# A change to a kernel

A Trainium2 kernel in raw Bass. Each change is traced through the code before it is run; then its result is given, and at the end why.

## The inputs

From the reference program:

~~~python
kernel_name = 'mk_gnn_ffn_d2_gnn_r32_17fb08'
~~~

The reference program's inputs, by name, type and shape:

~~~text
x: float32 [3125, 256]
src: int32 [50000]
dst: int32 [50000]
edge_type_64: int32 [50000]
L0_gnn_W: float32 [256, 256]
L0_gnn_a_src: float32 [8, 32]
L0_gnn_a_dst: float32 [8, 32]
L0_gnn_bias: float32 [256]
L0_ffn_Wr: float32 [256, 8]
L0_ffn_br: float32 [8]
L0_ffn_W1: float32 [8, 256, 512]
L0_ffn_b1: float32 [8, 512]
L0_ffn_W2: float32 [8, 512, 256]
L0_ffn_b2: float32 [8, 256]
L0_ffn_gamma: float32 [256]
L0_ffn_beta: float32 [256]
L1_gnn_query_emb: float32 [256]
L1_gnn_Wq: float32 [256, 256]
L1_gnn_bq: float32 [256]
L1_gnn_Wk: float32 [256, 256]
L1_gnn_bk: float32 [256]
L1_gnn_Wv: float32 [256, 256]
L1_gnn_bv: float32 [256]
L1_gnn_rel_w: float32 [64, 64]
L1_gnn_Wo: float32 [256, 256]
L1_gnn_bo: float32 [256]
L1_gnn_gamma: float32 [256]
L1_gnn_beta: float32 [256]
L1_ffn_router_w: float32 [32, 256]
L1_ffn_router_b: float32 [32]
L1_ffn_W1: float32 [32, 256, 64]
L1_ffn_b1: float32 [32, 64]
L1_ffn_W2: float32 [32, 64, 256]
L1_ffn_b2: float32 [32, 256]
~~~

## The kernel

This version passes the check below. Parts that the changes do not touch are left out, as marked.

~~~python
from contextlib import ExitStack
import numpy as np
import concourse.bass as bass
from concourse import mybir
F32 = mybir.dt.float32
BF16 = mybir.dt.bfloat16
I32 = mybir.dt.int32
U32 = mybir.dt.uint32
ALU = mybir.AluOpType
ACT = mybir.ActivationFunctionType
AX_X = mybir.AxisListType.X
P = 128
N = 3125
E = 50000
D = 256
# ... lines 16 to 23 left out
BATCH = 16
STEPS = -(-(TILES + WIN - 1) // (2 * BATCH)) * 2 * BATCH
SC = 4
SP = STEPS // SC
NEG = -1e30
BANK = 512
UNR = 5
# ... lines 31 to 35 left out
H0, F0 = 8, 32
R0 = D + H0
H1, F1 = 4, 64
LONG = 2 * BATCH
# ... lines 40 to 42 left out
class Chain:
    def __init__(self, eng, sem, count=0):
        self.eng, self.sem, self.count, self.at = eng, sem, count, None
    def enter(self, i, per, trips, first=0):
        self.entered, self.per, self.trips = self.count, per, trips
        self.at = None if isinstance(i, int) else self.count + (i * per if not first else i * per - first * per)
# ... lines 49 to 54 left out
    def inc(self, ins):
        ins.then_inc(self.sem, 1)
        self.count += 1
    def wait(self):
        self.eng.wait_ge(self.sem, self.value())
    def link(self, ins):
        self.inc(ins)
        self.wait()
# ... lines 63 to 66 left out
def wait(eng, sem, value):
    if not isinstance(value, int) or value > 0:
        eng.wait_ge(sem, value)
# ... lines 70 to 78 left out
def allocate(ctx, nc, k):
    def dram(name, shape, dt):
        return nc.dram_tensor(name, shape, dt).ap()
    def sb(name, shape, dt=F32):
        return ctx.enter_context(nc.sbuf_tensor(name, shape, dt))
    k.dve_steps = ctx.enter_context(nc.semaphore("dve_steps"))
    k.ln_var = ctx.enter_context(nc.semaphore("ln_var"))
    k.ln_std = ctx.enter_context(nc.semaphore("ln_std"))
    k.ln_rounds = 0
    k.loads_in = ctx.enter_context(nc.semaphore("loads_in"))
# ... lines 89 to 98 stand in the diff
    k.kv_rows = dram("kv_rows", [NPAD, R1], F32)
    k.xin1_rows = dram("xin1_rows", [NPAD, D], F32)
    k.x_rows = dram("x_rows", [NPAD, D], F32)
    slots = WIN + 31
    k.sorted_rows = dram("sorted_rows", [slots * P, COMB], F32)
    k.ident = sb("ident", [P, P])
    k.iota_row = sb("iota_row", [P, P])
# ... lines 106 to 109 left out
    k.rel_col = sb("rel_col", [P, STEPS])
    k.src_col = sb("src_col", [P, STEPS], I32)
    k.win_row = sb("win_row", [1, STEPS + BATCH], I32)
    k.joined = sb("joined", [8, 3, STEPS + BATCH])
# ... lines 114 to 122 left out
class Norm:
    def __init__(self, ctx, nc, k, name, turn=0, turns=1):
        self.stats = ctx.enter_context(nc.sbuf_tensor(name + "_stats", [P, UNR, 6], F32))
        self.mv = ctx.enter_context(nc.sbuf_tensor(name + "_mv", [P, UNR, 2], F32))
# ... lines 127 to 129 left out
        self.before, self.turns = k.ln_rounds + turn + 1, turns
# ... lines 131 to 134 left out
    def on_vector(self, v, c, i, x_of):
# ... lines 136 to 140 left out
        for j in range(UNR):
            ins = v.bn_aggr(self.mv[:, j, :], self.stats[:, j, :])
            if j < UNR - 1:
                c.inc(ins)
        ins.then_inc(self.var_ready, 1)
# ... lines 146 to 152 left out
def prepare_and_project(nc, k, a):
    with ExitStack() as ctx:
        def sb(name, shape, dt=F32):
            return ctx.enter_context(nc.sbuf_tensor(name, shape, dt))
        def ps(name, shape):
            return ctx.enter_context(nc.psum_tensor(name, shape, F32))
        def sem(name):
            return ctx.enter_context(nc.semaphore(name))
# ... lines 161 to 163 left out
        count = sb("count", [TP, TC])
# ... lines 165 to 169 left out
        iota_s = sb("iota_s", [TP, STEPS])
        hit = sb("hit", [TP, TC, STEPS])
        hit2 = sb("hit2", [TP, STEPS])
# ... lines 173 to 179 stand in the diff
        rel = sb("rel", [SP, SC, P])
# ... lines 181 to 188 stand in the diff
        w0 = sb("w0", [P, DC, D])
        a_col = sb("a0_col", [P, 2, DC])
        amask = sb("amask", [P, DC, H0])
        ablk = sb("ablk", [P, DC, 2, H0])
        wx = sb("wx0", [P, DC, RW])
        ad = sb("ad0f", [P, WIN, H0])
        ad_r = sb("ad0r", [P, WIN, H0])
# ... lines 196 to 198 left out
        norm = Norm(ctx, nc, k, "ln0")
        ps_a = ps("ps_a", [P, BANK])
        ps_b = ps("ps_b", [P, BANK])
# ... lines 202 to 207 stand in the diff
        kept = sem("edges_kept")
# ... lines 209 to 215 stand in the diff
        normed = sem("normed0")
        turned = sem("turned0")
        xt_ready = sem("xt0_ready")
# ... lines 219 to 222 left out
        marks = {}
# ... lines 224 to 229 left out
        def _(v):
# ... lines 231 to 239 left out
            def tiles_of_steps():
                v.wait_ge(ready, SHAPED)
                v.wait_ge(pe_done, 1)
# ... lines 243 to 274 left out
            def windows_of_steps():
                v.wait_ge(pe_done, 2)
                pv = ps_b[0:SP, 0:2 * SC].rearrange("p (c j) -> p c j", j=2)
                c.inc(v.tensor_copy(tile_i[:, :], pv[:, :, 0]))
# ... lines 279 to 294 stand in the diff
                marks["rows"] = c.count
                c.inc(v.tensor_copy(rel_b[:, :, :], rel[:, :, :]))
                c.inc(v.tensor_copy(typ_b[:, :, :], rows_f[:, :, 2, :]))
                c.link(v.memset(cut[:, :, :], 0.0))
                c.link(v.tensor_tensor(cut[:, :, 1:P], rows_f[:, :, 0, 1:P], rows_f[:, :, 0, 0:P - 1], ALU.not_equal))
                c.link(v.tensor_scalar(cut[:, :, 1:P], cut[:, :, 1:P], NEG, None, ALU.mult))
                marks["stores"] = c.count
            def columns_of_steps():
# ... lines 303 to 314 stand in the diff
                c.link(v.tensor_scalar(k.joined[:, :, :], k.joined[:, :, :], NEG, None, ALU.mult))
            def split_destinations(first, last):
                v.wait_ge(h_ready, last)
                at = slice(first, last)
# ... lines 319 to 339 left out
        def _(pool):
# ... lines 341 to 349 left out
            pool.memset(k.ident[:, :], 0.0).then_inc(ready, 1)
# ... lines 351 to 393 left out
            pool.wait_ge(k.dve_steps, marks["tile"])
# ... lines 395 to 400 left out
        def _(act):
# ... lines 402 to 411 left out
            act.copy(wx[:, :, 0:D], ps_w[:, :, :]).then_inc(wxr, 1)
# ... lines 413 to 424 left out
        def _(pe):
            pe.wait_ge(ready, SHAPED)
            pe.wait_ge(k.dve_steps, marks["count"])
            pe.matmul(ps_a[0:TP, 0:TC], tril[:, :], count[:, :], start=True, stop=True)
            pe.matmul(ps_a[0:TP, 8:8 + TC], k.ones[0:TP, 0:TP], count[:, :], start=True, stop=True
                      ).then_inc(pe_done, 1)
# ... lines 431 to 435 left out
            pe.wait_ge(k.dve_steps, marks["hit"])
# ... lines 437 to 442 left out
            pe.transpose(ps_b[:, 48:48 + H1], k.hselT4[:, :], k.ident[0:H1, 0:H1]).then_inc(pe_done, 1)
            pe.wait_ge(k.dve_steps, marks["ablk"])
# ... lines 445 to 462 left out
            def columns():
                pe.wait_ge(k.dve_steps, marks["rows"])
                for sc in range(SC):
                    pe.transpose(ps_a[:, sc * SP:(sc + 1) * SP], rel[:, sc, :], k.ident[0:SP, 0:SP])
# ... lines 467 to 475 stand in the diff
                    pe.wait_ge(wxr, 2)
                if w:
                    multiply(w - 1)
        @block.sync
        def _(sp):
            def store_rows(r):
                for lo, hi in LOTS:
                    first, last = r * UNR + lo, r * UNR + hi
# ... lines 484 to 493 stand in the diff
                             v[0:CL * TP * P].rearrange("(c p e) -> p c e", c=CL, e=P)).then_inc(loaded, 16)
                sp.dma_start(tiles[0:96, CL, j, :],
                             v[CL * TP * P:FULL * P].rearrange("(p e) -> p e", e=P)).then_inc(loaded, 16)
            sp.wait_ge(ready, 3)
            for j, name in enumerate(("dst", "src", "edge_type_64")):
# ... lines 499 to 501 left out
            for j, name in enumerate(("L0_gnn_a_src", "L0_gnn_a_dst")):
# ... lines 503 to 508 left out
                lo, hi = r * UNR, min((r + 1) * UNR, WIN - 1)
                sp.dma_start(k.x[:, lo:hi, :], a["x"][lo * P:hi * P, :].rearrange("(w p) d -> p w d", p=P)
                             ).then_inc(x_in[r], 16)
            sp.dma_start(k.x[0:LAST, WIN - 1, :], a["x"][(WIN - 1) * P:N, :]).then_inc(x_in[WROUNDS - 1], 16)
# ... lines 513 to 544 stand in the diff
GROUPS = BATCH // GROUP
BATCHES = STEPS // BATCH
QP = 2
PAIRS = BATCH // QP
def edges_first(nc, k, a, ctx, accs):
    H, F, PH = H0, F0, BATCH * H0
    n = "e0_"
    def sb(name, shape, dt=F32):
        return ctx.enter_context(nc.sbuf_tensor(n + name, shape, dt))
    def ps(name, shape):
        return ctx.enter_context(nc.psum_tensor(n + name, shape, F32))
    def sem(name):
        return ctx.enter_context(nc.semaphore(n + name))
    R = 3
# ... lines 559 to 562 left out
    cut = [sb(f"cut{b}", [PH, P + 4]) for b in ring]
    to_dst = [sb(f"to_dst{b}", [P, BATCH * P], BF16) for b in ring]
    of_dst = [sb(f"of_dst{q}", [P, GROUP, P]) for q in range(GROUPS)]
    sc = sb("scores", [P, BATCH, H])
# ... lines 567 to 572 left out
    run = sb("run", [H, STEPS + 1])
    back = sb("back", [H, BATCH + 1])
    ctxt = sb("ctxt", [H, 2, BATCH])
# ... lines 576 to 582 left out
    fac = sb("fac", [P, H])
# ... lines 584 to 587 left out
    ps_t = ps("turned", [P, BANK])
    A = 2 * P
    ps_tip = ps_t[0:H, A:A + 2 * BATCH]
# ... lines 591 to 597 stand in the diff
    distances = sem("distances")
    looked = sem("looked")
    scored = sem("scored")
# ... lines 601 to 606 left out
    ctx_back = sem("ctx_back")
    diff_ready = sem("diff_ready")
    prob_ready = sem("prob_ready")
# ... lines 610 to 621 stand in the diff
    def wait_kept(eng, m):
        if m >= 0:
            eng.wait_ge(kept[m % 2], PER_BATCH * (m // 2 + 1))
    block = ctx.enter_context(nc.Block())
    def windows(eng, name):
        sets = []
        def load(m):
            regs = [eng.alloc_register(f"{n}{name}{len(sets)}_{s}") for s in range(BATCH)]
            sets.append(regs)
            eng.load(regs, k.win_row[0:1, m * BATCH:(m + 1) * BATCH])
            return [eng.snap(r, donate=True, min_val=0, max_val=WIN - 1) for r in regs]
        return load
    @block.sync
    def _(sp):
        def load_rel(m):
# ... lines 637 to 644 stand in the diff
            for q in range(GROUPS):
                sp.wait_ge(hot_ready, m * GROUPS + q + 1)
                at = m * BATCH + q * GROUP
                sp.dma_start(k.step_of[:, at:at + GROUP, :], of_dst[q][:, :, :]).then_inc(kept[m % 2], 16)
# ... lines 649 to 651 left out
        sp.dma_start(bias[:, :], a["L0_gnn_bias"].partition_broadcast(P)).then_inc(bias_in, 16)
        for m in range(BATCHES):
            if m + R < BATCHES:
                sp.wait_ge(diff_ready, m + 1)
                load_rel(m + R)
                load_cut(m + R)
            keep_one_hots(m)
        for m in (BATCHES - 2, BATCHES - 1):
# ... lines 660 to 675 stand in the diff
        def scores(m):
            b = m % R
            v.wait_ge(looked, m + 1)
            v.wait_ge(rows_in[b], 16 * BATCH * (m // R + 1))
            c.link(v.tensor_reduce(sc[:, :, :], look.rearrange("p s j h -> p s h j"), AX_X, ALU.add))
            c.link(v.tensor_tensor(sc[:, :, :], sc[:, :, :], g[b][:, :, D:D + H], ALU.add))
            v.scalar_tensor_tensor(out=sc2[:, :, :], in0=sc[:, :, :], scalar=0.2, in1=sc[:, :, :],
                                   op0=ALU.mult, op1=ALU.max).then_inc(scored, 1)
# ... lines 684 to 687 left out
        def step_maxima(m):
            v.wait_ge(sc_turned, m + 1)
            v.wait_ge(steps_in[m % R], 32 * (m // R + 1))
            scans(m % R, NEG, NEG)
            v.tensor_scalar(tip[0:PH, 0, :], k.mask8[:, :], fwd[:, P - 1:P], None, ALU.mult)
            v.tensor_scalar(tip[0:PH, 1, :], k.mask8[:, :], bwd[:, 0:1], None, ALU.mult).then_inc(tips, 1)
        def across_steps(m):
            lo = m * BATCH
            v.wait_ge(tips_by_head, m + 1)
            c.inc(v.tensor_tensor_scan(run[:, lo + 1:lo + BATCH + 1], k.joined[0:H, 1, lo:lo + BATCH],
                                       ps_tip[:, 0:BATCH], run[:, lo:lo + 1], ALU.add, ALU.max))
            c.link(v.tensor_tensor_scan(back[:, BATCH - 1::-1], k.joined[0:H, 2, lo:lo + BATCH][:, ::-1],
                                        ps_tip[:, 2 * BATCH - 1:BATCH - 1:-1], NEG, ALU.add, ALU.max))
            c.inc(v.tensor_tensor(ctxt[:, 0, :], run[:, lo:lo + BATCH], k.joined[0:H, 0, lo:lo + BATCH], ALU.add))
            c.link(v.tensor_tensor(ctxt[:, 1, :], back[:, 1:BATCH + 1], k.joined[0:H, 0, lo + 1:lo + BATCH + 1],
                                   ALU.add))
            c.link(v.tensor_tensor(new_max[:, :], back[:, 0:1], ctxt[:, 0, 0:1], ALU.max))
            v.tensor_scalar(fall[:, :], ctxt[:, 0, 0:1], new_max[:, 0:1], -80.0, ALU.subtract, ALU.max
                            ).then_inc(fall_ready, 1)
            v.tensor_scalar(node0[:, :], k.iota_row[0:H, :], rel[m % R][0:H, 0:1], None, ALU.is_equal)
        def factors(m):
            v.wait_ge(factor_ready, m + 1)
            v.scalar_tensor_tensor(out=diag[:, :], in0=k.ident[0:H, 0:H], scalar=factor[:, 0:1],
                                   in1=k.ident[0:H, 0:H], op0=ALU.mult, op1=ALU.subtract).then_inc(ctx_ready, 1)
        def differences(m, w=None, adds=()):
            v.wait_ge(ctx_back, m + 1)
            c.inc(v.tensor_tensor(ini2[:, :, :], ps_ctx.rearrange("p (j s) -> p j s", j=2),
                                  k.mask8[:, :].unsqueeze(1).to_broadcast([PH, 2, BATCH]), ALU.mult))
            add(m - 1, adds[0:1], w)
            c.wait()
            c.inc(v.tensor_copy(fac[:, :], ps_fac))
            c.inc(v.tensor_reduce(ini[:, :], ini2[:, :, :], AX_X, ALU.add))
            add(m - 1, adds[1:2], w)
            c.wait()
            scans(m % R, ini[:, 0:1], ini[:, 1:2])
            add(m - 1, adds[2:3], w)
            c.link(v.tensor_tensor(fwd[:, :], fwd[:, :], bwd[:, :], ALU.max))
            v.tensor_tensor(diff[:, :], ps_t[0:PH, 0:P], fwd[:, :], ALU.subtract).then_inc(diff_ready, 1)
        def rescale(m, w):
            wait(v, added, m * BATCH)
            for acc in accs:
                sums = acc[:, w[0], D:R0]
                vals = acc[:, w[0], 0:D].rearrange("p (h f) -> p h f", h=H)
                c.inc(v.scalar_tensor_tensor(out=sums, in0=fac[:, :], scalar=1.0, in1=sums,
                                             op0=ALU.add, op1=ALU.mult))
                c.inc(v.scalar_tensor_tensor(out=vals, in0=fac[:, :].unsqueeze(2).to_broadcast([P, H, F]), scalar=1.0,
                                             in1=vals, op0=ALU.add, op1=ALU.mult))
            c.wait()
# ... lines 736 to 747 stand in the diff
            steps = slice(lo, lo + GROUP // 2)
            vals = g[m % R][:, steps, 0:D].rearrange("p s (h f) -> p s h f", h=H)
# ... lines 750 to 756 stand in the diff
                v.wait_ge(summed, t + 1)
                wait(v, added, t + 1 - len(accs))
                acc = accs[s % len(accs)]
                v.tensor_tensor(acc[:, w[s], :], acc[:, w[s], :], psm[t % NB], ALU.add).then_inc(added, 1)
        def add_bias(r):
            at = slice(r * UNR, (r + 1) * UNR)
            v.wait_ge(bias_in, all_bias_in)
# ... lines 764 to 770 stand in the diff
        step_maxima(0)
# ... lines 772 to 778 stand in the diff
            rescale(m, w)
            values(m, 0, 0)
            values(m, 0, 1)
            step_maxima(m + 1)
            hot(m, 1)
            values(m, 1, 0)
            values(m, 1, 1)
            across_steps(m + 1)
            add(m, [0], w)
            hot(m, 2)
            add(m, [1], w)
            values(m, 2, 0)
# ... lines 791 to 813 stand in the diff
            if m >= BATCHES:
                return
            act.wait_ge(steps_in[m % R], 32 * (m // R + 1))
            wait_kept(act, m - R)
            act.activation(to_dst[m % R][:, :], rel[m % R][:, :], ACT.Abs, scale=-1.0, bias=k.iota_col[:, 0:1]
                           ).then_inc(distances, 1)
            act.wait_ge(distances, m + 1)
            act.activation(to_dst[m % R][:, :], to_dst[m % R][:, :], ACT.Relu, scale=-1.0, bias=k.ones[:, 0:1]
                           ).then_inc(masks_ready, 1)
        def values(m, steps):
            for s in steps:
                row = g[m % R][:, s, :]
                for h in range(H):
                    x = row[:, h * F:(h + 1) * F]
                    ins = act.activation(x, x, ACT.Copy, scale=row[:, D + h:D + h + 1])
            if steps[-1] == BATCH - 1:
                ins.then_inc(msg_ready, 1)
# ... lines 831 to 833 left out
        def probabilities(m):
# ... lines 835 to 837 left out
            act.copy(g[m % R][:, :, D:D + H],
                     ps_p.rearrange("p (s h) -> p s h", h=H)).then_inc(prob_in_rows, 1)
# ... lines 840 to 843 left out
        for m in range(LAST_BATCH):
            masks(m + 2)
            act.wait_ge(prob_in_rows, m + 1)
# ... lines 847 to 850 left out
        act.wait_ge(prob_in_rows, BATCHES)
        values(LAST_BATCH, range(12, 16))
    @block.tensor
    def _(pe):
        load_windows = windows(pe, "pe_w")
# ... lines 856 to 866 left out
        def turn_scores(m):
            pe.wait_ge(scored, m + 1)
            wait(pe, prob_in_rows, m)
# ... lines 870 to 875 left out
        def turn_context(m):
            pe.wait_ge(ctx_ready, m + 1)
            pe.matmul(ps_ctx, k.hselT8[:, :], ctxt[:, :, :].rearrange("h j s -> h (j s)"), start=True, stop=True)
            pe.matmul(ps_fac, node0[:, :], diag[:, :], start=True, stop=True).then_inc(ctx_back, 1)
        def turn_probabilities(m):
            pe.wait_ge(prob_ready, m + 1)
            pe.transpose(ps_p, prob[:, :], k.ident[:, :]).then_inc(prob_turned, 1)
        def sums(m, steps):
            for s in steps:
# ... lines 885 to 890 stand in the diff
                pe.matmul(psm[t % NB], of_dst[q][:, s % GROUP, :], g[m % R][:, s, :], start=True, stop=True
                          ).then_inc(summed, 1)
        look_up(0, load_windows(0), range(BATCH))
# ... lines 894 to 897 left out
        look_up(1, load_windows(1), range(BATCH))
# ... lines 899 to 912 left out
        pe.wait_ge(prob_in_rows, BATCHES)
        sums(LAST_BATCH, range(BATCH))
def edges_second(nc, k, ctx, acc):
    H, F = H1, F1
    LOTS2 = STEPS // LONG
    PAIRS2 = LONG // QP
    CHUNK = 8
    CHUNKS = STEPS // CHUNK
    CHUNK_PAIRS = CHUNK // QP
    FIRST_SUM = 12
    plo = D - H
    n = "e1_"
    def sb(name, shape, dt=F32):
        return ctx.enter_context(nc.sbuf_tensor(n + name, shape, dt))
    def ps(name, shape):
        return ctx.enter_context(nc.psum_tensor(n + name, shape, F32))
    def sem(name):
        return ctx.enter_context(nc.semaphore(n + name))
# ... lines 931 to 950 left out
    cut = [sb(f"cut{b}", [P, P + 4]) for b in two]
    of_dst = [sb(f"of_dst{q}", [P, GROUP, P]) for q in range(GROUPS)]
# ... lines 953 to 958 left out
    run = sb("run", [H, STEPS + 1])
    back = sb("back", [H, LONG + 1])
    ctxt = sb("ctxt", [H, 2, LONG])
# ... lines 962 to 968 left out
    fac = sb("fac", [P, H])
    MW = H + D
# ... lines 971 to 998 left out
    cut_in = sem("cut_in")
    hot_in = [sem(f"hot_in{q}") for q in range(GROUPS)]
# ... lines 1001 to 1014 left out
    prob_in_rows = sem("prob_in_rows")
    msg_ready = {"act": sem("msg_ready"), "pool": sem("msg_by_pool")}
# ... lines 1017 to 1031 left out
    def message_by_tensor(eng, t):
        row = rows_at(t, 1)[:, 0, :]
        vals = row[:, D:2 * D].rearrange("p (h f) -> p h f", h=H)
        return eng.tensor_tensor(vals, vals, row[:, plo:plo + H].unsqueeze(2).to_broadcast([P, H, F]), ALU.mult)
    @block.sync
    def _(sp):
        def load_labels(h):
# ... lines 1039 to 1042 left out
            for half in two:
                steps = slice((h + half) * CHUNK, (h + half + 1) * CHUNK)
# ... lines 1045 to 1048 left out
            if h * CHUNK % LONG == 0:
                wait(sp, summed, m * LONG - 2 * LONG)
                sp.dma_start(node0[m % 2][:, :], k.step_of[0, m * LONG, :].partition_broadcast(H)
                             ).then_inc(labels_in[b], 16)
        def load_hots(g):
            wait(sp, summed, (g - GROUPS + 1) * GROUP)
            sp.dma_start(of_dst[g % GROUPS][:, :, :], k.step_of[:, g * GROUP:(g + 1) * GROUP, :]
# ... lines 1056 to 1063 stand in the diff
            load_cut(m)
        for g in range(GROUPS):
            load_hots(g)
        def slot_of_labels(h):
            return (h - 1) * CHUNK_PAIRS - PAIRS2 - 2
        def slot_of_hots(g):
            return ((g - GROUPS + 1) * GROUP + FIRST_SUM - 2) // QP
        h, g = 2, GROUPS
# ... lines 1072 to 1089 left out
    def _(pool):
        load_windows = windows(pool, "pool_win")
# ... lines 1092 to 1111 left out
        for t in range(STEPS - SLOTS2, STEPS):
# ... lines 1113 to 1120 left out
            if message_of[t] == "pool":
                pool.wait_ge(prob_in_rows, t // LONG + 1)
                message_by_tensor(pool, t).then_inc(msg_ready["pool"], 1)
    @block.vector
    def _(v):
        c = k.chain_on(v)
        load_windows = windows(v, "dve_win")
        def masks(h):
            v.wait_ge(*labels_of(h))
            typ = to_typ[h // 2 % 2]
            v.tensor_scalar(typ[:, :], typ[:, :], typ_no[:, 0:1], None, ALU.is_equal).then_inc(masks_ready, 1)
# ... lines 1132 to 1139 left out
        def score_multiply(m, q):
            v.wait_ge(k.dve_steps, with_relation[m * PAIRS2 + q])
# ... lines 1142 to 1155 left out
        def ends_of_steps(m, made):
            v.wait_ge(k.dve_steps, made)
            v.tensor_scalar(tip[:, 0, :], k.mask4[:, :], fwd[:, P - 1:P], None, ALU.mult)
            v.tensor_scalar(tip[:, 1, :], k.mask4[:, :], bwd[:, 0:1], None, ALU.mult).then_inc(tips, 1)
        def across_steps(m):
            lo = m * LONG
            v.wait_ge(by_head, 2 * m + 1)
            c.inc(v.tensor_tensor_scan(run[:, lo + 1:lo + LONG + 1], k.joined[0:H, 1, lo:lo + LONG],
                                       ps_tip[:, 0:LONG], run[:, lo:lo + 1], ALU.add, ALU.max))
            c.inc(v.tensor_tensor_scan(back[:, LONG - 1::-1], k.joined[0:H, 2, lo:lo + LONG][:, ::-1],
                                       ps_tip[:, 2 * LONG - 1:LONG - 1:-1], NEG, ALU.add, ALU.max))
            return c.count
        def context_rows(m, made):
            lo = m * LONG
            v.wait_ge(k.dve_steps, made)
# ... lines 1171 to 1173 left out
        def newest_maximum(m):
            v.wait_ge(k.dve_steps, contexts_made[m])
            c.inc(v.tensor_tensor(new_max[:, :], back[:, 0:1], ctxt[:, 0, 0:1], ALU.max))
            return c.count
        def fall_of_maximum(m, made):
            v.wait_ge(k.dve_steps, made)
            v.tensor_scalar(fall[:, :], ctxt[:, 0, 0:1], new_max[:, 0:1], -80.0, ALU.subtract, ALU.max
                            ).then_inc(by_vector, 1)
        def factors(m):
            v.wait_ge(factor_ready, m)
            v.scalar_tensor_tensor(out=diag[:, :], in0=k.ident[0:H, 0:H], scalar=factor[:, 0:1],
                                   in1=k.ident[0:H, 0:H], op0=ALU.mult, op1=ALU.subtract).then_inc(by_vector, 1)
# ... lines 1186 to 1190 left out
        def reduce_contexts(made):
            v.wait_ge(k.dve_steps, made)
            c.inc(v.tensor_reduce(ini[:, :], ini2[:, :, :], AX_X, ALU.add))
            return c.count
        def maxima(made):
            v.wait_ge(k.dve_steps, made)
            c.inc(v.tensor_tensor(fwd[:, :], fwd[:, :], bwd[:, :], ALU.max))
            return c.count
        def differences(made):
            v.wait_ge(k.dve_steps, made)
            v.tensor_tensor(diff[:, :], ps_t[:, 0:P], fwd[:, :], ALU.subtract).then_inc(diff_ready, 1)
        def rescale(m, w):
            wait(v, added, m * LONG)
            sums = acc[:, w, 0:H]
            vals = acc[:, w, H:MW].rearrange("p (h f) -> p h f", h=H)
            c.inc(v.scalar_tensor_tensor(out=sums, in0=fac[:, :], scalar=1.0, in1=sums, op0=ALU.add, op1=ALU.mult))
            c.inc(v.scalar_tensor_tensor(out=vals, in0=fac[:, :].unsqueeze(2).to_broadcast([P, H, F]), scalar=1.0,
                                         in1=vals, op0=ALU.add, op1=ALU.mult))
            c.wait()
        def add(t, w):
            if t < 0 or t in pool_no:
                return
            v.wait_ge(summed, t + 1)
            if t % LONG == LONG - 2 and t + 2 < STEPS:
                c.inc(v.tensor_copy(fac[:, :], bank[t % NB][:, FAC:FAC + H]))
            wait(v, added, t)
            v.tensor_tensor(acc[:, w[t % 8], :], acc[:, w[t % 8], :], psm[t % NB], ALU.add).then_inc(added, 1)
# ... lines 1218 to 1231 left out
        for m in range(LOTS2):
            more = m + 1 < LOTS2
            for q in range(PAIRS2):
                first = m * LONG + 2 * q - FIRST_SUM
                if more:
                    score_add(m + 1, q)
                if q == 1:
                    v.wait_ge(transposed, 2 * m + 1)
                    v.wait_ge(cut_in, 16 * max(m + 1, 2))
# ... lines 1241 to 1266 left out
                elif q == 3:
                    v.wait_ge(k.dve_steps, made)
                    made = scans(m, ini[:, 0:1], ini[:, 1:2])
                if first == m * LONG and m:
                    v.wait_ge(k.dve_steps, c.count)
# ... lines 1272 to 1285 left out
    def _(act):
        def message(t):
            if message_of[t] != "act":
                return
            row = rows_at(t, 1)[:, 0, :]
            for h in range(H):
                x = row[:, D + h * F:D + (h + 1) * F]
                ins = act.activation(x, x, ACT.Copy, scale=row[:, plo + h:plo + h + 1])
            ins.then_inc(msg_ready["act"], 1)
# ... lines 1295 to 1297 left out
        def probabilities(m):
# ... lines 1299 to 1304 left out
            for lo, hi in pieces(m):
                t = m * LONG + lo
                ins = act.copy(rows_at(t, hi - lo)[:, :, plo:plo + H], turned[:, lo:hi, :])
            ins.then_inc(prob_in_rows, 1)
# ... lines 1309 to 1316 left out
        for m in range(LOTS2):
            probabilities(m)
            act.wait_ge(prob_in_rows, m + 1)
# ... lines 1320 to 1327 left out
    def _(pe):
        load_windows = windows(pe, "pe_win")
        def look(m, q):
# ... lines 1331 to 1336 left out
            if pair >= 2:
                pe.wait_ge(k.dve_steps, with_relation[pair - 2])
# ... lines 1339 to 1351 left out
        def turn_scores(m):
            pe.wait_ge(scored, (m + 1) * PAIRS2)
            wait(pe, prob_in_rows, m)
# ... lines 1355 to 1360 left out
        def turn_context(m):
            pe.wait_ge(k.dve_steps, contexts_made[m])
            pe.matmul(ps_ctx, k.hselT4[:, :], ctxt[:, :, :].rearrange("h j s -> h (j s)"), start=True, stop=True
                      ).then_inc(by_head, 1)
        def turn_probabilities(m):
            pe.wait_ge(prob_ready, m + 1)
            pe.transpose(ps_t[:, P:2 * P], prob[:, :], k.ident[:, :]).then_inc(transposed, 1)
        def add_up(t):
# ... lines 1369 to 1372 left out
            if s % GROUP == 0:
                g = t // GROUP
                pe.wait_ge(hot_in[g % GROUPS], 16 * (g // GROUPS + 1))
# ... lines 1376 to 1388 left out
        for m in range(LOTS2):
            for q in range(PAIRS2):
                first = m * LONG + 2 * q - FIRST_SUM
# ... lines 1392 to 1408 left out
def mix_first(nc, k, a):
    with ExitStack() as ctx:
        def sb(name, shape, dt=F32):
            return ctx.enter_context(nc.sbuf_tensor(name, shape, dt))
        def sem(name):
            return ctx.enter_context(nc.semaphore(name))
# ... lines 1415 to 1421 left out
        ps_t = [ctx.enter_context(nc.psum_tensor(f"ps1_t{i}", [P, BANK], F32)) for i in range(TB)]
# ... lines 1423 to 1431 left out
        def _(sp):
            sp.dma_start(k.wr[:, :, :], a["L0_ffn_Wr"].rearrange("(c p) e -> p c e", p=P)).then_inc(k.loads_in, 16)
            sp.dma_start(k.br[:, :], a["L0_ffn_br"].unsqueeze(0)).then_inc(k.loads_in, 16)
        @block.vector
        def _(v):
# ... lines 1437 to 1446 left out
            for r in range(WROUNDS):
                b, at = r % 2, slice(r * UNR, (r + 1) * UNR)
                vals = k.acc0[:, at, 0:D]
# ... lines 1450 to 1453 left out
                v.wait_ge(k.dve_steps, summed)
# ... lines 1455 to 1458 left out
                v.wait_ge(k.dve_steps, bounded)
# ... lines 1460 to 1469 left out
                for j in range(UNR):
                    ins = v.bn_aggr(k.mv1[:, r * UNR + j, :], stats[b][:, j, :])
                    if j < UNR - 1:
                        c.inc(ins)
                ins.then_inc(k.ln_var, 1)
# ... lines 1475 to 1481 left out
        def _(act):
# ... lines 1483 to 1491 left out
            for r in range(WROUNDS):
# ... lines 1493 to 1495 left out
                act.wait_ge(k.dve_steps, shifted[r])
# ... lines 1497 to 1520 left out
def route_first(nc, k, a):
    with ExitStack() as ctx:
        def sb(name, shape, dt=F32):
            return ctx.enter_context(nc.sbuf_tensor(name, shape, dt))
        def sem(name):
            return ctx.enter_context(nc.semaphore(name))
# ... lines 1527 to 1529 left out
        one = sb("one", [1, 8])
        idx_u = sb("idx_u", [1, 8], U32)
        tw = sb("tw", [1, TOP])
        ps = ctx.enter_context(nc.psum_tensor("ps_route", [P, BANK], F32))
# ... lines 1534 to 1536 left out
        pe_done = sem("route_pe")
        picked = sem("picked")
        block = ctx.enter_context(nc.Block())
        marks = {}
# ... lines 1541 to 1602 left out
def feed_first(nc, k, a):
    with ExitStack() as ctx:
        def sb(name, shape, dt=F32):
            return ctx.enter_context(nc.sbuf_tensor(name, shape, dt))
        def sem(name):
            return ctx.enter_context(nc.semaphore(name))
# ... lines 1609 to 1629 left out
        ps_b = ctx.enter_context(nc.psum_tensor("ps2_b", [P, BANK], F32))
# ... lines 1631 to 1667 left out
        def _(pe):
            for i in range(WROUNDS):
                for t in range(UP):
                    ef, half = t // 2, t % 2
# ... lines 1672 to 1693 left out
        def _(act):
            for i in range(WROUNDS):
                for t in range(UP):
                    ef, half = t // 2, t % 2
# ... lines 1698 to 1712 left out
        def _(v):
# ... lines 1714 to 1718 left out
            def statistics(stats, mv_of, x_of):
# ... lines 1720 to 1722 left out
                for j in range(UNR):
                    ins = v.bn_aggr(mv_of[:, j, :], stats[:, j, :])
# ... lines 1725 to 1791 left out
def feed_forward_tensors(ctx, nc, k):
    def sb(name, shape, dt=F32):
        return ctx.enter_context(nc.sbuf_tensor(name, shape, dt))
# ... lines 1795 to 1808 left out
def project_second(nc, k, a):
    with ExitStack() as ctx:
        def sb(name, shape, dt=F32):
            return ctx.enter_context(nc.sbuf_tensor(name, shape, dt))
        def sem(name):
            return ctx.enter_context(nc.semaphore(name))
        def bank(name):
            return ctx.enter_context(nc.psum_tensor(name, [P, BANK], F32))
# ... lines 1817 to 1878 left out
        def _(sp):
# ... lines 1880 to 1882 left out
            for r in range(WROUNDS):
                first = r * UNR
# ... lines 1885 to 1899 left out
        def _(v):
            c = k.chain_on(v)
            def statistics():
# ... lines 1903 to 1905 left out
                for j in range(LATE):
                    ins = v.bn_aggr(mv[:, j, :], stats[:, j, :])
# ... lines 1908 to 1944 left out
        def _(act):
            def take(i):
                act.wait_ge(turned, i + 1)
                wait(act, mm_done, i + 1 - UNR)
                for c in range(DC):
                    ins = act.activation(xt[:, i % UNR, c, :], ps_t[i % 2][:, c * P:(c + 1) * P], ACT.Identity,
# ... lines 1951 to 1998 left out
def mix_second(nc, k, a):
    with ExitStack() as ctx:
        def sb(name, shape, dt=F32):
            return ctx.enter_context(nc.sbuf_tensor(name, shape, dt))
        def sem(name):
            return ctx.enter_context(nc.semaphore(name))
        def bank(name):
            return ctx.enter_context(nc.psum_tensor(name, [P, BANK], F32))
# ... lines 2007 to 2082 left out
        def _(v):
            c = k.chain_on(v)
            def message(r):
# ... lines 2086 to 2089 left out
                vals = val[b][:, 0:n, :].rearrange("p w (h f) -> p w h f", h=H1)
# ... lines 2091 to 2098 left out
            def statistics(which, r, of):
# ... lines 2100 to 2103 left out
                for w in range(lo, hi):
                    ins = v.bn_aggr(mv[:, which, w, :], stats[:, which, w - lo, :])
# ... lines 2106 to 2244 left out
def place(nc, k, a):
    with ExitStack() as ctx:
        def sb(name, shape, dt=F32):
            return ctx.enter_context(nc.sbuf_tensor("place_" + name, shape, dt))
        def sem(name):
            return ctx.enter_context(nc.semaphore(name))
        before = sb("before", [P, P])
# ... lines 2252 to 2254 left out
        hot = sb("hot", [P, WIN, E1])
        count = sb("count", [P, E1, WIN])
        run = sb("run", [P, E1, WIN])
# ... lines 2258 to 2265 left out
        ps_b = [ctx.enter_context(nc.psum_tensor(f"ps6_b{i}", [P, BANK], F32)) for i in range(2)]
# ... lines 2267 to 2273 left out
        marks = {}
# ... lines 2275 to 2350 left out
        def sb(name, shape, dt=F32):
            return ctx.enter_context(nc.sbuf_tensor(name, shape, dt))
        def sem(name):
            return ctx.enter_context(nc.semaphore(name))
# ... lines 2355 to 2489 left out
        def sb(on, name, shape, dt=F32):
            return on.enter_context(nc.sbuf_tensor(name, shape, dt))
# ... lines 2492 to 2552 left out
~~~

## The check

Each version is built for the chip and then run in the instruction-level simulator with its race detector on. The run must end, and the outputs must be finite and agree with the reference within bounds. A version can fail by a data race, a semaphore race, a deadlock, NaN or inf, wrong values, a read of memory that it has not written, or a refusal by the build. The simulator fills memory that was never written with NaN and refuses most reads of bytes that still belong to an earlier tile.

## Change 1, to the kernel above

~~~diff
--- before.py
+++ after.py
@@ -89,10 +89,7 @@
     k.edge_rows = dram("edge_rows", [TROWS, 3 * P], I32)
     k.step_rel = dram("step_rel", [STEPS + BATCH, P], BF16)
     k.step_typ = dram("step_typ", [STEPS + BATCH, P], BF16)
-    k.step_cut8 = dram("step_cut8", [STEPS, H0, P + 4], F32)
-    k.step_cut4 = dram("step_cut4", [STEPS, H1, P + 4], F32)
-    k.step_ends = dram("step_ends", [2, STEPS], F32)
-    k.step_win = dram("step_win", [1, STEPS], I32)
+    k.step_cut = dram("step_cut", [STEPS, P + 4], F32)
     k.step_to = dram("step_to", [P, STEPS * P], BF16)
     k.step_of = dram("step_of", [P, STEPS, P], F32)
     k.h_rows = dram("h_rows", [NPAD, R0], F32)
@@ -173,7 +170,6 @@
         step_no = sb("step_no", [SP, SC])
         tile_i = sb("tile_i", [SP, SC], I32)
         win_f = sb("win_f", [SP, SC])
-        win_i = sb("win_i", [SP, SC], I32)
         win_x = sb("win_x", [SP, SC])
         rows = sb("rows", [SP, SC, 3, P], I32)
         rows_f = sb("rows_f", [SP, SC, 3, P])
@@ -181,8 +177,8 @@
         rel_b = sb("rel_b", [SP, SC, P], BF16)
         typ_b = sb("typ_b", [SP, SC, P], BF16)
         cut = sb("cut", [SP, SC, P + 4])
-        ends_f = sb("ends_f", [SP, 2, SC])
-        ends_r = sb("ends_r", [8, 2, STEPS])
+        ends_f = sb("ends_f", [SP, 2, SC, 8])
+        ends_r = sb("ends_r", [8, STEPS])
         single = sb("single", [8, STEPS])
         RW = D + 2 * H0
         XN = 2 * UNR
@@ -202,6 +198,7 @@
         ps_t = [ps(f"ps0_t{i}", [P, BANK])[:, 0:D].rearrange("p (c n) -> p c n", c=DC) for i in range(2)]
         ps_h = [ps(f"ps0_h{i}", [P, BANK])[:, 0:RW] for i in range(2)]
         ps_w = ps("ps0_w", [P, 2, D])
+        wins = ps_w.rearrange("p c f -> p (c f)")[0:1, 0:STEPS]
         ps_v = ps("ps0_a", [P, BANK])[:, 0:DC * 2 * H0].rearrange("p (c j) -> p c j", c=DC)
         ready = sem("pool_consts")
         loaded, all_loaded = k.loads_in, k.expect_loads(9)
@@ -209,7 +206,6 @@
         pe_done = sem("prep_pe")
         gathered = sem("rows_gathered")
         stored = sem("prep_stored")
-        reread = sem("ends_reread")
         x_in = [sem(f"x_in{r}") for r in range(WROUNDS)]
         wt = sem("w0_transposed")
         wxr = sem("wx0_ready")
@@ -279,16 +275,15 @@
                 marks["tile"] = c.count
                 c.link(v.tensor_tensor(win_f[:, :], step_no[:, :], pv[:, :, 1], ALU.add))
                 c.link(v.tensor_scalar(win_f[:, :], win_f[:, :], float(WIN - 1), None, ALU.min))
-                c.link(v.tensor_copy(win_i[:, :], win_f[:, :]))
                 c.link(v.tensor_scalar(win_x[:, :], win_f[:, :], float(P), None, ALU.mult))
                 c.inc(v.tensor_copy(k.hsel8[:, :], ps_b[:, 32:32 + H0]))
                 c.inc(v.tensor_copy(k.hsel4[:, :], ps_b[:, 48:48 + H1]))
             def rows_of_steps():
                 v.wait_ge(gathered, 16 * SC)
                 c.link(v.tensor_copy(rows_f[:, :, :, :], rows[:, :, :, :]))
-                c.inc(v.tensor_copy(ends_f[:, 0, :], rows_f[:, :, 0, 0]))
-                c.inc(v.tensor_copy(ends_f[:, 1, :], rows_f[:, :, 0, P - 1]))
-                marks["ends"] = c.count
+                eight = [SP, SC, 8]
+                c.inc(v.tensor_copy(ends_f[:, 0, :, :], rows_f[:, :, 0, 0].unsqueeze(2).to_broadcast(eight)))
+                c.inc(v.tensor_copy(ends_f[:, 1, :, :], rows_f[:, :, 0, P - 1].unsqueeze(2).to_broadcast(eight)))
                 for j in range(SC):
                     c.inc(v.tensor_scalar(rel[:, j, :], rows_f[:, j, 0, :], win_x[:, j:j + 1], None, ALU.subtract))
                 c.wait()
@@ -303,12 +298,17 @@
                 v.wait_ge(pe_done, 3)
                 c.inc(v.tensor_copy(k.rel_col[:, :], ps_a[:, 0:STEPS]))
                 c.inc(v.tensor_copy(k.src_col[:, :], ps_b[:, 0:STEPS]))
+                marks["columns"] = c.count
             def joins_of_steps():
-                v.wait_ge(reread, 32)
                 c.link(v.memset(k.joined[:, :, :], 1.0))
-                c.link(v.tensor_tensor(k.joined[:, 0, 1:STEPS], ends_r[:, 0, 1:STEPS], ends_r[:, 1, 0:STEPS - 1],
+                v.wait_ge(pe_done, 4)
+                first, last = ps_a[0:8, 0:STEPS], ps_b[0:8, 0:STEPS]
+                c.inc(v.tensor_copy(ends_r[:, :], last))
+                c.inc(v.tensor_copy(k.win_row[:, 0:STEPS], wins))
+                c.wait()
+                c.link(v.tensor_tensor(k.joined[:, 0, 1:STEPS], first[:, 1:STEPS], ends_r[:, 0:STEPS - 1],
                                        ALU.not_equal))
-                c.link(v.tensor_tensor(single[:, :], ends_r[:, 0, :], ends_r[:, 1, :], ALU.not_equal))
+                c.link(v.tensor_tensor(single[:, :], first, ends_r[:, :], ALU.not_equal))
                 c.inc(v.tensor_tensor(k.joined[:, 1, 0:STEPS], k.joined[:, 0, 0:STEPS], single[:, :], ALU.max))
                 c.link(v.tensor_tensor(k.joined[:, 2, 0:STEPS - 1], k.joined[:, 0, 1:STEPS], single[:, 0:STEPS - 1],
                                        ALU.max))
@@ -467,9 +467,19 @@
                 for sc in range(SC):
                     mm = pe.transpose(ps_b[:, sc * SP:(sc + 1) * SP], rows_f[:, sc, 1, :], k.ident[0:SP, 0:SP])
                 mm.then_inc(pe_done, 1)
+            def rows_over_steps():
+                pe.wait_ge(k.dve_steps, marks["columns"])
+                for sc in range(SC):
+                    at, one = slice(sc * SP, (sc + 1) * SP), k.ident[0:SP, 0:SP]
+                    pe.matmul(ps_a[0:8, at], ends_f[:, 0, sc, :], one, start=True, stop=True)
+                    pe.matmul(ps_b[0:8, at], ends_f[:, 1, sc, :], one, start=True, stop=True)
+                    mm = pe.matmul(wins[:, at], win_f[:, sc:sc + 1], one, start=True, stop=True)
+                mm.then_inc(pe_done, 1)
             for w in range(WIN + 1):
                 if w == 2 * UNR:
                     columns()
+                if w == 4 * UNR:
+                    rows_over_steps()
                 if w < WIN:
                     turn(w)
                 if w == 1:
@@ -484,10 +494,6 @@
                     sp.wait_ge(h_ready, last)
                     sp.dma_start(k.h_rows[first * P:last * P, :].rearrange("(w p) r -> p w r", p=P),
                                  h[:, first % XN:(first % XN) + hi - lo, 0:R0]).then_inc(h_kept[r % 2], 16)
-            def store_cuts(H, dst):
-                for c4 in range(SC):
-                    sp.dma_start(dst[c4 * SP:(c4 + 1) * SP, :, :],
-                                 cut[:, c4, :].unsqueeze(1).to_broadcast([SP, H, P + 4])).then_inc(stored, 16)
             for j, name in enumerate(("dst", "src", "edge_type_64")):
                 v = a[name]
                 sp.dma_start(tiles[:, 0:CL, j, :],
@@ -513,32 +519,17 @@
             sp.wait_ge(loaded, all_loaded)
             sp.dma_start(k.edge_rows[:, :].rearrange("(c p) (j e) -> p c j e", p=TP, e=P),
                          tiles[:, :, :, :]).then_inc(kept, 16)
-            sp.wait_ge(k.dve_steps, marks["ends"])
-            for j in range(2):
-                for c4 in range(SC):
-                    sp.dma_start(k.step_ends[j:j + 1, c4 * SP:(c4 + 1) * SP].rearrange("o p -> p o"),
-                                 ends_f[:, j, c4:c4 + 1]).then_inc(stored, 16)
-            for c4 in range(SC):
-                sp.dma_start(k.step_win[0:1, c4 * SP:(c4 + 1) * SP].rearrange("o p -> p o"),
-                             win_i[:, c4:c4 + 1]).then_inc(stored, 16)
             store_rows(0)
             store_rows(1)
-            sp.wait_ge(stored, 12 * 16)
-            sp.dma_start(ends_r[:, :, :].rearrange("p j s -> p (j s)"),
-                         k.step_ends[:, :].rearrange("j s -> (j s)").partition_broadcast(8)
-                         ).then_inc(reread, 16)
-            sp.dma_start(k.win_row[:, 0:STEPS], k.step_win[:, :]).then_inc(reread, 16)
             sp.wait_ge(k.dve_steps, marks["stores"])
             for dst, of in ((k.step_rel, rel_b), (k.step_typ, typ_b)):
                 sp.dma_start(dst[0:STEPS, :].rearrange("(c p) e -> p c e", p=SP), of[:, :, :]).then_inc(stored, 16)
                 sp.dma_start(dst[STEPS:STEPS + BATCH, :], of[0:BATCH, 0, :]).then_inc(stored, 16)
-            store_cuts(H0, k.step_cut8)
+            sp.dma_start(k.step_cut[:, :].rearrange("(c p) e -> p c e", p=SP), cut[:, :, :]).then_inc(stored, 16)
             store_rows(2)
-            store_cuts(H1, k.step_cut4)
             store_rows(3)
             store_rows(4)
-            sp.wait_ge(stored, 24 * 16)
-            sp.wait_ge(reread, 32)
+            sp.wait_ge(stored, 5 * 16)
             sp.wait_ge(h_kept[0], 32 * 3)
             sp.wait_ge(h_kept[1], 32 * 2)
 GROUP = 4
@@ -591,7 +582,6 @@
     ps_ctx = ps_t[0:PH, A + 2 * BATCH:A + 4 * BATCH]
     ps_fac = ps_t[:, A + 4 * BATCH:A + 4 * BATCH + H]
     look = ps("look", [P, BANK])[:, 0:3 * PH].rearrange("p (s j h) -> p s j h", j=3, h=H)
-    filled = sem("filled")
     steps_in = [sem(f"steps_in{b}") for b in ring]
     rows_in = [sem(f"rows_in{b}") for b in ring]
     masks_ready = sem("masks_ready")
@@ -610,12 +600,13 @@
     prob_turned = sem("prob_turned")
     prob_in_rows = sem("prob_in_rows")
     msg_ready = sem("msg_ready")
+    msg_by_pool = sem("msg_by_pool")
     hot_ready = sem("hot_ready")
     summed = sem("summed")
     added = sem("added")
-    FILLED = 4
     LAST_BATCH = BATCHES - 1
     BY_ACT = (3,)
+    BY_POOL = {(m, q): j * 2 + i + 1 for j, m in enumerate((LAST_BATCH - 1, LAST_BATCH)) for i, q in enumerate((1, 2))}
     kept = [sem(f"one_hots_kept{j}") for j in two]
     PER_BATCH = 16 * (1 + GROUPS)
     bias_in, all_bias_in = k.loads_in, k.expect_loads(1)
@@ -637,8 +628,9 @@
             sp.dma_start(rel[m % R][:, :], k.step_rel[m * BATCH:(m + 1) * BATCH, :].rearrange("s e -> (s e)")
                          .partition_broadcast(P)).then_inc(steps_in[m % R], 16)
         def load_cut(m):
-            sp.dma_start(cut[m % R][:, :], k.step_cut8[m * BATCH:(m + 1) * BATCH, :, :].rearrange("s h e -> (s h) e")
-                         ).then_inc(steps_in[m % R], 16)
+            steps = k.step_cut[m * BATCH:(m + 1) * BATCH, :]
+            sp.dma_start(cut[m % R][:, :],
+                         steps.unsqueeze(1).to_broadcast([BATCH, H, P + 4])).then_inc(steps_in[m % R], 16)
         def keep_one_hots(m):
             sp.wait_ge(masks_ready, m + 1)
             sp.dma_start(k.step_to[:, m * BATCH * P:(m + 1) * BATCH * P], to_dst[m % R][:, :]).then_inc(kept[m % 2], 16)
@@ -660,16 +652,19 @@
             wait_kept(sp, m)
     @block.gpsimd
     def _(pool):
-        pool.memset(run[:, 0:1], NEG).then_inc(filled, 1)
-        pool.memset(back[:, :], NEG).then_inc(filled, 1)
-        pool.memset(ctxt[:, :, :], NEG).then_inc(filled, 1)
-        pool.memset(fac[:, :], 0.0).then_inc(filled, 1)
         for t in range(STEPS):
             if t >= R * BATCH and t % GROUP == 0:
                 pool.wait_ge(summed, t - R * BATCH + GROUP)
             pool.indirect_dma_start(out=g[t // BATCH % R][:, t % BATCH, :], out_offset=None, in_=k.h_rows[:, :],
                                     in_offset=bass.IndirectOffsetOnAxis(ap=k.src_col[:, t:t + 1], axis=0)
                                     ).then_inc(rows_in[t // BATCH % R], 16)
+        for m, q in BY_POOL:
+            pool.wait_ge(prob_in_rows, m + 1)
+            for s in range(q * GROUP, (q + 1) * GROUP):
+                row = g[m % R][:, s, :]
+                vals = row[:, 0:D].rearrange("p (h f) -> p h f", h=H)
+                ins = pool.tensor_tensor(vals, vals, row[:, D:D + H].unsqueeze(2).to_broadcast([P, H, F]), ALU.mult)
+            ins.then_inc(msg_by_pool, 1)
     @block.vector
     def _(v):
         c = k.chain_on(v)
@@ -736,12 +731,11 @@
         def hot(m, q):
             at = m * BATCH + q * GROUP
             wait(v, summed, at - BATCH + GROUP)
-            wait_kept(v, m - 1)
-            ins = v.tensor_tensor(of_dst[q][:, :, :], k.iota_row[:, :].unsqueeze(1).to_broadcast([P, GROUP, P]),
-                                  k.rel_col[:, at:at + GROUP].unsqueeze(2).to_broadcast([P, GROUP, P]), ALU.is_equal)
-            if q in BY_ACT:
-                ins.then_inc(hot_ready, 1)
-        def values(m, q, half):
+            return v.tensor_tensor(of_dst[q][:, :, :], k.iota_row[:, :].unsqueeze(1).to_broadcast([P, GROUP, P]),
+                                   k.rel_col[:, at:at + GROUP].unsqueeze(2).to_broadcast([P, GROUP, P]), ALU.is_equal)
+        def hot_alone(m, q):
+            hot(m, q).then_inc(hot_ready, 1)
+        def values(m, q, half, groups=1):
             if q == half == 0:
                 v.wait_ge(prob_in_rows, m + 1)
             lo = q * GROUP + half * GROUP // 2
@@ -750,7 +744,7 @@
             pr = ps_p.rearrange("p (s h) -> p s h", h=H)[:, steps, :]
             ins = v.tensor_tensor(vals, vals, pr.unsqueeze(3).to_broadcast([P, GROUP // 2, H, F]), ALU.mult)
             if half:
-                ins.then_inc(hot_ready, 1)
+                ins.then_inc(hot_ready, groups)
         def add(m, steps, w):
             for s in steps:
                 t = m * BATCH + s
@@ -764,7 +758,10 @@
             c.inc(v.tensor_tensor(k.x[:, at, :], k.x[:, at, :], bias[:, :].unsqueeze(1).to_broadcast([P, UNR, D]),
                                   ALU.add))
         load_windows = windows(v, "dve_w")
-        v.wait_ge(filled, FILLED)
+        c.inc(v.memset(run[:, 0:1], NEG))
+        c.inc(v.memset(back[:, :], NEG))
+        c.inc(v.memset(ctxt[:, :, :], NEG))
+        c.inc(v.memset(fac[:, :], 0.0))
         for acc in accs:
             c.link(v.memset(acc[:, :, :], 0.0))
         scores(0)
@@ -772,7 +769,7 @@
         across_steps(0)
         factors(0)
         differences(0)
-        for m in range(LAST_BATCH):
+        for m in range(LAST_BATCH - 1):
             scores(m + 1)
             hot(m, 0)
             w = load_windows(m)
@@ -791,23 +788,41 @@
             factors(m + 1)
             add(m, [2], w)
             values(m, 2, 1)
-            hot(m, 3)
+            hot_alone(m, 3)
             add(m, [3], w)
             add(m, range(4, 8), w)
             differences(m + 1, w, [8, 9, 10])
             add(m, range(11, BATCH), w)
             if m >= 5 and m % 4 == 1 and m // 4 <= WROUNDS:
                 add_bias(m // 4 - 1)
-        w = load_windows(LAST_BATCH)
-        rescale(LAST_BATCH, w)
-        for q in range(GROUPS):
-            hot(LAST_BATCH, q)
-            if q not in BY_ACT:
-                values(LAST_BATCH, q, 0)
-                values(LAST_BATCH, q, 1)
-            if q:
-                add(LAST_BATCH, range((q - 1) * GROUP, q * GROUP), w)
-        add(LAST_BATCH, range(BATCH - GROUP, BATCH), w)
+        m = LAST_BATCH - 1
+        w = load_windows(m)
+        hot(m, 0)
+        rescale(m, w)
+        values(m, 0, 0)
+        values(m, 0, 1)
+        scores(LAST_BATCH)
+        hot_alone(m, 1)
+        hot_alone(m, 2)
+        step_maxima(LAST_BATCH)
+        add(m, range(0, 2), w)
+        across_steps(LAST_BATCH)
+        add(m, [2], w)
+        hot_alone(m, 3)
+        add(m, [3], w)
+        factors(LAST_BATCH)
+        last_w = load_windows(LAST_BATCH)
+        add(m, range(4, 8), w)
+        differences(LAST_BATCH, w, [8, 9, 10])
+        hot(LAST_BATCH, 0)
+        hot(LAST_BATCH, 1)
+        add(m, range(11, BATCH), w)
+        values(LAST_BATCH, 0, 0)
+        values(LAST_BATCH, 0, 1, groups=2)
+        rescale(LAST_BATCH, last_w)
+        hot_alone(LAST_BATCH, 2)
+        hot_alone(LAST_BATCH, 3)
+        add(LAST_BATCH, range(BATCH), last_w)
     @block.scalar
     def _(act):
         def masks(m):
@@ -885,6 +900,8 @@
                 t, q = m * BATCH + s, s // GROUP
                 if s % GROUP == 0:
                     pe.wait_ge(hot_ready, m * GROUPS + q + 1)
+                    if (m, q) in BY_POOL:
+                        pe.wait_ge(msg_by_pool, BY_POOL[m, q])
                     if q in BY_ACT:
                         pe.wait_ge(msg_ready, m * len(BY_ACT) + (q - BY_ACT[0] + 1))
                 wait(pe, added, t - NB + 1)
@@ -1056,8 +1073,9 @@
                          ).then_inc(hot_in[g % GROUPS], 16)
         def load_cut(m):
             b = m % 2
-            sp.dma_start(cut[b][:, :], k.step_cut4[m * LONG:(m + 1) * LONG, :, :].rearrange("s h e -> (s h) e")
-                         ).then_inc(cut_in, 16)
+            steps = k.step_cut[m * LONG:(m + 1) * LONG, :]
+            sp.dma_start(cut[b][:, :],
+                         steps.unsqueeze(1).to_broadcast([LONG, H, P + 4])).then_inc(cut_in, 16)
         for h in two:
             load_labels(h)
         for m in two:
~~~

### Trace

1. The hunks, in order.
 - DRAM: `step_cut8`, `step_cut4`, `step_ends` and `step_win` give way to one `step_cut` [STEPS, 132].
 - Prepare phase tensors: `win_i` is gone, `ends_f` becomes [SP, 2, SC, 8], `ends_r` becomes [8, STEPS], and `wins` is a view of the `ps_w` bank. Semaphore `reread` is gone.
 - DVE: `ends_f` is broadcast eightfold, `marks["columns"]` is added, and `joins_of_steps` reads `ps_a`, `ps_b` and `wins`.
 - PE: `rows_over_steps` at w == 4*UNR.
 - SP: small stores are removed, one cut store is added, and the `stored` total is 5*16.
 - `edges_first`: `filled` is gone and the memsets move to DVE. `msg_by_pool` and `BY_POOL` are new. `load_cut` broadcasts in the DMA. `hot` loses `wait_kept` and the tail is reordered.
 - PE `sums` waits on `msg_by_pool`; `edges_second` has a broadcasting `load_cut`.

2. Sizes: 50000 edges give 391 tiles and WIN is 25, so STEPS = ceil(415/32)*32 = 416, SP = 104, BATCHES = 26, LAST_BATCH = 25, and GROUPS = 4.

3. `rows_over_steps`: `pe.matmul(ps_a[0:8, at], ends_f[:, 0, sc, :], one, ...)` has K = 104, M = 8, N = 104, and the four pieces fill columns 0..415 of 512. `wins` has M = 1. Does PE overwrite data still needed? `ps_a` and `ps_b` were last read by the copies into `rel_col` and `src_col`, and `pe.wait_ge(k.dve_steps, marks["columns"])` follows both. `ps_w` is read by `act.copy(wx..., ps_w)`, which signals `wxr`, and PE waits `wxr` 2 around w = 1, before w = 20. Each matmul has start=True and nothing accumulates, so cleared written-bits do no harm. Writers of `ends_f` and `win_f` count earlier on the same chain. Closed.

4. `joins_of_steps` waits `pe_done` 4: increments come from the count matmuls (1), the second group (2), `columns` (3) and `rows_over_steps` (4), all from PE in order. `first` is the sole PSUM input of each `tensor_tensor`, as the Trainium skill's PSUM page demands. `c.wait()` stands between the copy into `ends_r` and its read. The place of the call is in left-out lines, so the loop position cannot be checked; nothing printed shows a cycle.

5. SP: `stored` gets two stores for each of `step_rel` and `step_typ` plus one cut store, 5 in all, matching `5 * 16`. `cut` is complete by `marks["stores"]`, which the store waits for.

6. `load_cut` sends [16, 8, 132] into [128, 132]. The element order agrees: partition 8*s+h gets row s, 16896 elements on each side. A source may repeat in a DMA. Whether the builder accepts unequal shapes is not shown; this stays a small doubt.

7. The DVE memsets of `run`, `back`, `ctxt`, `fac` count on `c`, and the following `c.link` on each `acc` waits for the full count. That closes the removal of `filled`.

8. Pool products: `BY_POOL` is (24,1):1, (24,2):2, (25,1):3, (25,2):4. Pool issues them in that order, after `prob_in_rows` m+1, and PE waits the matching value before reading. All operands are in SBUF. Group 3 stays with ACT and group 0 with DVE. No row has two writers.

9. `hot_ready`: a main batch gives one each from `values(m,0,1)`, `values(m,1,1)`, `values(m,2,1)` and `hot_alone(m,3)`. Batch 24 gives 1 + 1 + 1 + 1, reaching 100. Batch 25 gives 2, then 1, then 1, reaching 104. PE's `m * GROUPS + q + 1` is met throughout. In the tail, `rescale(25)` waits `added` 400 after all adds of batch 24, and `hot(25, 2)` wants `summed` 396. No cycle appears.

10. `hot` wrote `of_dst[q]` after `wait(v, summed, ...)` and `wait_kept(v, m - 1)`; only the first remains. Who else reads `of_dst[q]`? PE does, covered by `summed`. SP does too: `sp.dma_start(k.step_of[...], of_dst[q][:, :, :]).then_inc(kept[m % 2], 16)`, issued after `hot_ready` m*4+q+1. There is one buffer per q, reused each batch, so `hot(m, q)` must follow the end of batch m-1's DMA from that buffer.

11. Does another chain carry that completion to DVE? The printed waits on `kept` are SP's closing ones and ACT's `wait_kept(act, m - R)` in `masks(m)`, that is, `masks(m+2)` waits for batch m-1. Take m = 5. `hot(5, 0)` needs the batch 4 DMA; the wait for it is in `masks(7)`, in ACT's iteration 5. Before `hot(5, 0)`, DVE has waited in `scores(6)` on `looked` 7, which needs at most `masks(6)`, hence batch 3. It has waited `summed` 68, matmuls of batch 4, which says nothing of SP's DMA. `prob_in_rows` 6, waited later in `values(5, 0, 0)`, comes from `probabilities(5)`; the printed loop bounds place it in ACT's iteration 4, after `masks(6)` again. So `hot(5, 0)` has no order against the DMA of (4, 0), and likewise `hot(5, 1)`.

12. First trip: `hot(1, 0)` rewrites `of_dst[0]`, which SP's batch 0 DMA reads. `masks(3)` is the one that waits `kept` for batch 0, and DVE has passed only `looked` 3, from masks 0 to 2. Unordered already here. At the end, `hot(25, 0)` needs batch 24 kept; `masks(27)` would wait for it, but `masks` returns at `m >= BATCHES`. Only SP's final waits cover batch 24, and DVE does not observe them before `hot(25, 0)`. The Trainium skill's DMA page says that the completion semaphore is the ordering a kernel author has, so a DMA having been issued, or PE having finished, does not stand in for it.

13. Could SP's issue be tied indirectly? SP's `diff_ready` wait orders SP behind DVE, the wrong direction. The `steps_in` waits that reach DVE before `hot(m, 0)` are for the loads of batches up to m+1, which SP issues before `keep_one_hots(m - 1)`. No printed line closes it.

14. Weighing: the PSUM reuse, pool counts and store totals close. The DMA shape mismatch is a lesser doubt that would surface at build. The removed `wait_kept(v, m - 1)` leaves a DVE write and a DMA read of `of_dst` unordered on every batch from 1 on, whatever the timing. The forecast is a data race in SBUF.

Verdict before the run: it fails with a data race (chance of passing: 12 in 100).

### Result

The version failed with a data race.

~~~text
RaceCondition: Single-core race (core 0)
WRITE(e0_of_dst0) without proper synchronization with prior op READ(e0_of_dst0) that updates e0_one_hots_kept0 to 32, but this WRITE only waited on e0_one_hots_kept0 >= 0. The prior op is SDMA packets on HWDGE queue of SP (qSPDynamicHW) engines 0,1,2,3,4,5,6,7,8,9,10,11,12,13,14,15 (#46 on engine 0).
Prior Instruction I-883 :  SP DMACopy wait:S[e0_hot_ready]>=1 out=[dt.float32@step_of_set:[[53248, 128], [1, 512]]] in=[dt.float32@e0_of_dst0_set:[[512, 128], [1, 512]]] queue=qSPDynamicHW mode=Copy oob_is_err=True cce_op=AluOpType.bypass single_packet=False ant_dge_precooked=True  update:S[e0_one_hots_kept0]+=16
Current Instruction I-2835 : DVE TensorTensor wait:S[e0_summed]>=4 out=[dt.float32@e0_of_dst0_set:[[512, 128], [1, 512]]] in=[dt.float32@iota_row_set:[[128, 128], [0, 4], [1, 128]], dt.float32@rel_col_set+16:[[416, 128], [1, 4], [0, 128]]] op=AluOpType.is_equal 
~~~

## Trying a fix

Step 12 found this fault. I-883 is SP's store from `e0_of_dst0` for batch 0, adding 16 to `e0_one_hots_kept0`; I-2835 is `hot(1, 0)`, whose wait `e0_summed` >= 4 covers PE alone. DVE must again wait for batch m - 1 in `kept`.

~~~diff
--- before.py
+++ after.py
@@ -732,4 +732,5 @@
             at = m * BATCH + q * GROUP
             wait(v, summed, at - BATCH + GROUP)
+            wait_kept(v, m - 1)
             return v.tensor_tensor(of_dst[q][:, :, :], k.iota_row[:, :].unsqueeze(1).to_broadcast([P, GROUP, P]),
                                    k.rel_col[:, at:at + GROUP].unsqueeze(2).to_broadcast([P, GROUP, P]), ALU.is_equal)
~~~

`wait_kept(v, m - 1)` makes every `hot` call follow the full completion of the previous batch's stores. The new risk is a deadlock in the reordered tail, but `hot_alone(24, 3)` has brought `hot_ready` to 100 before `hot(25, 0)` waits, so SP can finish batch 24. Batch 25's increments follow the waits in `hot(24, q)`. A second fault in the pool products or left-out PE order remains possible. Chance of passing: 88 in 100.

The patched version passed the check.

The pass confirms that the missing wait was the fault and that the tail runs to its end with the wait in place; the patched version was not run on a chip. The patch cures the fault and gives up rewriting `of_dst` while the previous batch's stores still run. That wait covers all of batch m - 1's stores, so one wait before each batch's first `hot` call would also do.

## Why change 1 failed

The deciding rule is the message's: a DVE write to SBUF must wait for an earlier DMA's read of the same bytes. The Trainium skill's DMA page agrees that the completion semaphore is the ordering an author has. Before the change, `wait_kept(v, m - 1)` in `hot` supplied it. The result on a chip could be wrong: if DVE overtook the DMA, `k.step_of` could hold some of batch 1's one-hots where `edges_second` reloads batch 0's (not run).

The trace in hindsight. The forecast was right; steps 10 to 12 decided it, down to the first trip. Recounted, the counts in steps 9 and 11 hold: `summed` 68 for `hot(5, 0)`, 396 for `hot(25, 2)`, `added` 400, `hot_ready` 100 and 104. Step 11's place for `probabilities(5)` rested on left-out lines, and step 4 left the position of `joins_of_steps` open. Step 6's doubt about the DMA shapes is settled for the build: the failing version ran to a race report, and the patched version, with the same `load_cut`, passes. Step 9's finding of no cycle agrees with that pass.

To carry over. When a change removes a wait before a buffer is rewritten, list every reader of that buffer, DMA stores included, and check that each reader's completion still reaches the writer; a wait on the matmul's semaphore does not by itself cover a DMA reading the same bytes.
